# A change to a kernel

A Trainium2 kernel in raw Bass. Each change is traced through the code before it is run; then its result is given, and at the end why.

## The inputs

From the reference program:

~~~python
kernel_name = 'mk_gnn_ffn_d4_gnn_r8_0a086c'
~~~

The reference program's inputs, by name, type and shape:

~~~text
x: float32 [2500, 256]
src: int32 [42500]
dst: int32 [42500]
edge_attr_64: float32 [42500, 64]
L0_gnn_We: float32 [64, 256]
L0_gnn_be: float32 [256]
L0_gnn_W: float32 [256, 256]
L0_gnn_b: float32 [256]
L0_gnn_gamma: float32 [256]
L0_gnn_beta: float32 [256]
L0_ffn_Wr: float32 [256, 8]
L0_ffn_br: float32 [8]
L0_ffn_W1: float32 [8, 256, 256]
L0_ffn_b1: float32 [8, 256]
L0_ffn_g1: float32 [8, 256]
L0_ffn_be1: float32 [8, 256]
L0_ffn_m1: float32 [8, 256]
L0_ffn_v1: float32 [8, 256]
L0_ffn_W2: float32 [8, 256, 256]
L0_ffn_b2: float32 [8, 256]
L0_ffn_g2: float32 [8, 256]
L0_ffn_be2: float32 [8, 256]
L0_ffn_m2: float32 [8, 256]
L0_ffn_v2: float32 [8, 256]
L0_ffn_Wo: float32 [8, 256, 256]
L0_ffn_bo: float32 [8, 256]
L1_gnn_W: float32 [256, 256]
L1_ffn_router_w1: float32 [256, 128]
L1_ffn_router_b1: float32 [128]
L1_ffn_router_w2: float32 [128, 6]
L1_ffn_router_b2: float32 [6]
L1_ffn_expert_w1: float32 [6, 256, 256]
L1_ffn_expert_b1: float32 [6, 256]
L1_ffn_expert_w2: float32 [6, 256, 256]
L1_ffn_expert_b2: float32 [6, 256]
L1_ffn_expert_w3: float32 [6, 256, 256]
L1_ffn_expert_b3: float32 [6, 256]
L2_gnn_W1: float32 [256, 256]
L2_gnn_b1: float32 [256]
L2_gnn_W2: float32 [256, 256]
L2_gnn_att_src: float32 [256]
L2_gnn_att_dst: float32 [256]
L2_gnn_b2: float32 [256]
L2_ffn_W_gat: float32 [256, 16]
L2_ffn_att_src: float32 [4, 4]
L2_ffn_att_dst: float32 [4, 4]
L2_ffn_b_gat: float32 [16]
L2_ffn_ln_gamma: float32 [16]
L2_ffn_ln_beta: float32 [16]
L2_ffn_W1: float32 [4, 256, 512]
L2_ffn_b1: float32 [4, 512]
L2_ffn_W2: float32 [4, 512, 256]
L2_ffn_b2: float32 [4, 256]
L2_ffn_edge_index: int32 [2, 131072]
L3_gnn_W: float32 [256, 256]
L3_ffn_router_w: float32 [8, 256]
L3_ffn_w1: float32 [8, 256, 256]
L3_ffn_b1: float32 [8, 256]
L3_ffn_w2: float32 [8, 256, 256]
L3_ffn_b2: float32 [8, 256]
~~~

## The kernel

This version passes the check below. Parts that the changes do not touch are left out, as marked.

~~~python
from contextlib import ExitStack, contextmanager
import concourse.bass as bass
from concourse import mybir
F32 = mybir.dt.float32
I32 = mybir.dt.int32
ALU = mybir.AluOpType
ACT = mybir.ActivationFunctionType
AX = mybir.AxisListType.X
ds = bass.ds
N, D = 2500, 256
P, T = 125, 20
E1, K1 = 42500, 340
E2, K2, P2 = 131072, 1024, 128
ED = 64
CH = 500
NC = N // CH
HALF = N // 2
JH = T // 2
PAIRS = N * N
BIG = 1e30
AGG = D + 1
EPS_LN = 1e-5
EPS_BN0 = 1e-5
EPS_BN = 1e-3
NO_KEY = 8e6
RANK = 1024
GR = 4
SUPER = 4
LOCAL = 40
ACROSS = ("stage_", "cleared", "key_rows", "keys_coded", "pairs2_coded", "zeroed", "t0_stored", "rows_added", "rows_in", "rows_coded", "pairs_added",
          "pairs_coded", "pairs2_added",
          "gathered", "codes_ready", "l2j_rect", "l2j_fourth", "outs_loaded", "l3e_w", "l3e_rows", "l2h_blocks", "l2m_blocks", "l2j_at", "l3a_at", "params_loaded", "ahead_loaded", "edge_added", "sum_kept", "edge_coded")
def build(nc, a, out):
    ctx = ExitStack()
    with ctx:
        def sb(name, shape, dt=F32):
            return ctx.enter_context(nc.sbuf_tensor(name, shape, dt))
        def dram(name, shape, dt=F32):
            return nc.dram_tensor(name, shape, dt, kind="Internal").ap()
        sems, ends = {}, {}
        here = [0]
        local = [ctx.enter_context(nc.semaphore(f"local{n}")) for n in range(LOCAL)]
        assert [x.num - local[0].num for x in local] == list(range(LOCAL))
        def sem(name):
            if name.startswith(ACROSS):
                if name not in sems:
                    sems[name] = ctx.enter_context(nc.semaphore(name))
                return sems[name]
            names = sems.setdefault(here[0], [])
            if name not in names:
                names.append(name)
            return local[names.index(name)]
        X = sb("X", [P, T, D])
        Y = sb("Y", [P, 5280])
        XT = sb("XT", [128, 2, N])
        ROWS = sb("ROWS", [128, 8, N])
# ... lines 57 to 66 stand in the diff
        LG = sb("LG", [P, T, 8])
        TMP = [sb(f"TMP{i}", [P, T, 8]) for i in range(3)]
        STATS = sb("STATS", [P, T, 6])
        MEAN = sb("MEAN", [P, T])
        RSTD = sb("RSTD", [P, T])
        C20 = [sb(f"C20_{i}", [P, T]) for i in range(4)]
        DEG = sb("DEG", [P, T])
        DINV = sb("DINV", [P, T])
        ROW = sb("ROW", [P, 4, D])
        ROW16 = sb("ROW16", [P, 16])
        PARAMS = sb("PARAMS", [128, 14, 16])
        W_SMALL = sb("W_SMALL", [128, 2, 32])
        RW1, RW2 = sb("RW1", [128, 2, 128]), sb("RW2", [128, 6])
        COLS = sb("COLS", [128, 6, 16])
        PS = ctx.enter_context(nc.psum_tensor("PS", [128, 8, 512], F32))
        ZEROS = sb("ZEROS", [1, 512])
        ONES = sb("ONES", [P, 1])
        GAT = [sb(f"GAT{i}", [P, T, 4]) for i in range(8)]
        x_table = dram("x_table", [N, D])
        sums = [dram(f"sums{c}", [N + 128, AGG]) for c in range(2)]
        pairs1 = dram("pairs1", [PAIRS + 128 * SUPER, 1])
        pairs2 = [dram(f"pairs2_{c}", [PAIRS + 128 * SUPER, 1]) for c in range(2)]
        SPARES = sb("SPARES", [128, SUPER])
        def rows_of(table):
            return table[0:PAIRS, :].rearrange("(t p n) o -> t p (n o)", p=P, n=N)
        def cols_of(v):
            return v.rearrange("e (m p) -> p (e m)", p=128)
        def bcast(v, n):
            return v.partition_broadcast(n)
        def over_tiles(row):
            return row.unsqueeze(1).to_broadcast([P, T, row.shape[-1]])
        def over_last(col, n):
            return col.unsqueeze(2).to_broadcast([P, T, n])
        def hold(eng, name, value):
            eng.wait_ge(sem(name), value)
            if not isinstance(value, int):
                eng.sem_inc(sem(f"tick_{eng.engine.value}"), 1)
        class Steps:
            def __init__(self, eng, name):
                self.eng, self.name, self.base, self.k = eng, name, 0, 0
            def go(self, ins):
                ins.then_inc(sem(self.name), 1)
                self.k += 1
            def wait(self, but=0):
                hold(self.eng, self.name, self.base + (self.k - but))
            def step(self, ins):
                self.go(ins)
                self.wait()
            @contextmanager
            def loop(self, count, each):
                start = self.base + self.k
                with self.eng.Fori(0, count) as i:
                    self.base, self.k = i * each + start, 0
# ... lines 120 to 133 left out
        def spread(sp, name, dst, src):
            for lanes in LANES:
                sp.dma_start(dst[lanes], src[lanes], allow_slow_non_contiguous=True).then_inc(sem(name), 16)
        class Loads:
            def __init__(self, sp, name):
                self.sp, self.name, self.n = sp, name, 0
            def spread(self, dst, src):
                spread(self.sp, self.name, dst, src)
                self.n += LOADED
            def __call__(self, dst, src):
                self.sp.dma_start(dst, src, allow_slow_non_contiguous=True).then_inc(sem(self.name), 16)
# ... lines 145 to 227 left out
        def put_norm(dve):
            return lambda t, dst: dve.tensor_scalar(dst.unsqueeze(1), X[:, ds(t, 1), :], MEAN[:, ds(t, 1)],
                                                    RSTD[:, ds(t, 1)], ALU.subtract, ALU.mult)
        XN = ROWS[0:P, 0:3, :].rearrange("p a b -> p (a b)")[:, 0:T * D].rearrange("p (t d) -> p t d", d=D)
        ZERO = ROWS[0:P, 6:8, :].rearrange("p a b -> p (a b)")
        DSTF, KEYF, DMT = flat(WORK, 1024, K1), flat(WORK, 1024 + K1, K1), flat(WORK, 1024 + 2 * K1, K1)
        XTF = XT[:].rearrange("p b n -> p (b n)")
        K2F, K2S = ROWS[:, 5, 0:K2], ROWS[:, 5, K2:2 * K2]
        S2F, D2F = flat(XTF, 0, K2), flat(XTF, K2, K2)
        S2I, D2I = S2F.bitcast(I32), D2F.bitcast(I32)
        SRCI = flat(WORK, 0, K1).bitcast(I32)
        DSTI = flat(WORK, K1, K1).bitcast(I32)
        SRCF = flat(WORK, 2 * K1, K1)
        KMS = ROWS[0:P, 4, 1200:1200 + K1]
        BF16 = mybir.dt.bfloat16
        S1 = K1 // SUPER
        PICK = ROWS[:, 5, 2304:2368].bitcast(BF16)
        DST_ROWS = flat(WORK, 2048, 2, SUPER * P)[0:S1]
        KEY1_ROWS = flat(XTF, 3048, 3, SUPER * P)[0:S1]
        KEY2_ROWS = [flat(ROWS[:, 3, :], 0, 3, 512), flat(ROWS[:, 7, :], 700, 3, 512)]
        BEFORE2 = flat(ROWS[:, 4, :], 300, 2 * SUPER - 1, 128)
# ... lines 249 to 252 left out
        def spares_of(rows, n):
            return SPARES[0:rows].unsqueeze(1).to_broadcast([rows, n // SUPER, SUPER])
# ... lines 255 to 264 left out
        def setup_act(act):
# ... lines 266 to 271 left out
            for to, what in ((SRCI, a["src"]), (DSTI, a["dst"])):
                for lanes in LANES:
                    load(to[lanes], what.rearrange("(p k) -> p k", p=P)[lanes])
            load(S2I, a["L2_ffn_edge_index"][0].rearrange("(p k) -> p k", p=P2))
            load(D2I, a["L2_ffn_edge_index"][1].rearrange("(p k) -> p k", p=P2))
            for g, (c0, c1) in enumerate(NORM_GROUPS):
# ... lines 278 to 281 left out
                for t in range(4 * c0, 4 * c1):
                    act.activation(XN[:, t, :], X[:, t, :], ACT.Identity, bias=C20[1][:, t:t + 1],
                                   scale=RSTD[:, t:t + 1]).then_inc(sem("ln0_norm"), 1)
            for n, (to, rows, width) in enumerate(((DST_ROWS, S1, SUPER * P), (KEY1_ROWS, S1, SUPER * P),
# ... lines 286 to 289 left out
        def setup_pe(pe):
            for n, (cols, lanes, first, count) in enumerate(((DSTF, P, 0, S1), (KEYF, P, 0, S1),
# ... lines 292 to 301 left out
        def setup_dve(dve):
# ... lines 303 to 307 left out
            st.go(dve.memset(PAIR1_CNT[96:128], 0.0))
# ... lines 309 to 334 left out
            dve.scalar_tensor_tensor(KEYF[0:P], SRCF[0:P], float(N), DSTF[0:P], ALU.mult, ALU.add
# ... lines 336 to 339 left out
            st.go(dve.tensor_scalar(S2F, S2F, float(N - 1), float(N), ALU.min, ALU.mult))
            st.step(dve.tensor_scalar(K2F, D2F, float(N), NO_KEY, ALU.is_ge, ALU.mult))
# ... lines 342 to 344 left out
            st.go(dve.tensor_copy(SROW[96:128], SPARE[96:128, 0:1].to_broadcast([32, K1])))
# ... lines 346 to 350 left out
            st.go(dve.tensor_copy(by_super(PAIR1_IDX[96:128]), SPARES[96:128].unsqueeze(1)
                                  .to_broadcast([32, K1 // SUPER, SUPER])))
            st.go(dve.tensor_tensor(by_super(KMS), by_super(KEYF[0:P]), spares_of(P, K1), ALU.subtract))
# ... lines 354 to 358 left out
        NG = K1 // GR
# ... lines 360 to 364 left out
        WE = flat(ROWS[:, 5, :], 2048, D)
        SROW = flat(XTF, 4548, K1).bitcast(I32)
        CODE_R = flat(ROWS[:, 3, :], 1600, K1)
        SM = flat(ROWS[:, 3, :], 1940, K1)
        LOW = flat(ROWS[:, 4, :], 1600, P)[0:P]
        BEFORE1 = flat(XTF, 0, 2 * SUPER - 1, P)[0:P]
        JUNK_EARLY = flat(XTF, 1000, SUPER, SUPER * 128)
        JUNK_LATE = flat(ROWS[:, 3, :], 0, SUPER, SUPER * 128)
        ZP, ZL = 25, 80
        S2, LATE = K2 // SUPER, 80
# ... lines 375 to 381 left out
        def steps_of(g):
            return [(j, 2, s) for j, s in enumerate(keys_of(g))] + [(3, 1, g)]
# ... lines 384 to 392 left out
        def key_codes(dve, n, kind, s, junk, bank):
            cols, counts, before, lanes = ((KEYF, PAIR1_CNT, BEFORE1, P) if kind == 1 else
                                           (K2F, PAIR_CNT, BEFORE2, 128))
# ... lines 396 to 404 left out
        def edges_sp(sp):
# ... lines 406 to 414 left out
            def zero(table, name, at):
                sp.dma_start(table[0:PAIRS, :].rearrange("(r p q f) o -> r p q (f o)", r=ZP, p=ZL, q=5)[at],
                             ZERO[0:ZL, 0:PAIRS // (ZP * ZL) // 5].unsqueeze(1).to_broadcast([ZL, 5, PAIRS // (ZP * ZL) // 5])
# ... lines 418 to 420 left out
            for c in range(2):
                spread(sp, f"zeroed_sums{c}", sums[c][0:N, :].rearrange("(q p r) d -> p q (r d)", p=P, r=10),
                       ZERO[:, 0:10 * AGG].unsqueeze(1).to_broadcast([P, 2, 10 * AGG]))
                sp.dma_start(sums[c][N:N + 128, :].rearrange("(a p) d -> p a d", p=64),
# ... lines 425 to 439 left out
        def edges_pe(pe):
# ... lines 441 to 481 left out
            sum_of(K1 - 1)
            stage_end(pe)
        N_PARAMS = 36
        def params(eng):
            loads = [(T_W, w256("L0_gnn_W"))]
            loads += [(COLS[:, c, 0:2], a[v].rearrange("(m p) -> p m", p=128))
                      for c, v in enumerate(("L0_gnn_b", "L0_gnn_gamma", "L0_gnn_beta"))]
            loads += [(PARAMS[:, 5 * layer + q, :], cols_of(a[f"L0_ffn_{v}{layer + 1}"]))
                      for layer in (0, 1) for q, v in enumerate(("g", "be", "m", "v", "b"))]
# ... lines 491 to 496 left out
            loads += [(ROW[:, r, :], bcast(a[v], P)) for r, v in enumerate(("L2_gnn_b1", "L2_gnn_att_src",
# ... lines 498 to 500 left out
            loads += [(R16[:, q, :], bcast(a[f"L2_ffn_{v}"].rearrange("h e -> (h e)") if q < 2 else a[f"L2_ffn_{v}"], P))
                      for q, v in enumerate(("att_src", "att_dst", "b_gat", "ln_gamma", "ln_beta"))]
# ... lines 503 to 505 left out
        def edges_act(act):
# ... lines 507 to 512 left out
            for k in range(K1):
# ... lines 514 to 516 left out
                act.activation(MSG[0:P, k % 2, 0:D], PS[0:P, 2 + k % 2, 0:D], ACT.Relu).then_inc(sem("msg_ready"), 1)
                if k:
                    keep(k - 1)
            keep(K1 - 1)
            stage_end(act)
        def coded1(dve, st, g, second):
            at = slice(GR * g, GR * g + GR)
            if not second:
                return st.go(dve.scalar_tensor_tensor(KMS[:, at], PAIR1_CNT[0:P, at], float(RANK), KMS[:, at],
                                                      ALU.is_lt, ALU.mult))
            dve.tensor_tensor(PAIR1_IDX[0:P, at], KMS[:, at], SPARES[0:P], ALU.add).then_inc(sem("pairs_coded"), 1)
        def coded2(dve, st, s0, s1, second):
            at = slice(SUPER * s0, SUPER * s1)
            if not second:
                return st.go(dve.scalar_tensor_tensor(K2S[:, at], PAIR_CNT[:, at], float(RANK), K2S[:, at],
                                                      ALU.is_lt, ALU.mult))
            dve.scalar_tensor_tensor(by_super(PAIR_IDX[:, at]), by_super(K2S[:, at]), 0.0,
                                     spares_of(128, SUPER * (s1 - s0)), ALU.min, ALU.add
                                     ).then_inc(sem("pairs2_coded"), 1)
        def edges_dve(dve):
# ... lines 537 to 547 left out
            for g in range(NG):
# ... lines 549 to 567 left out
                if g == 0:
                    st.go(dve.tensor_tensor(by_super(K2S), by_super(K2F), spares_of(128, K2), ALU.subtract))
# ... lines 570 to 588 left out
        def add_pair1(pool, n):
# ... lines 590 to 593 left out
            add_pair(pool, pairs1, "pairs_added", PAIR1_IDX, PAIR1_CNT, n)
# ... lines 595 to 598 left out
        def add_pair2(pool, n):
# ... lines 600 to 604 left out
            add_pair(pool, pairs2[c], f"pairs2_added{c}", PAIR_IDX, PAIR_CNT, n)
        def edges_pool(pool):
# ... lines 607 to 633 left out
            for k in range(K1):
                add(k)
                if k + 8 < K1:
# ... lines 637 to 639 left out
                for n in range(pairs, max(0, EARLY1 * (k + 1 - FIRST1) // (K1 - FIRST1))):
# ... lines 641 to 643 left out
        O0 = flat(WORK, 0, 2, N)
        SUMS = [Y[:, 0:T * AGG], flat(ROWS[0:P].rearrange("p a b -> p (a b)"), T * D, T * AGG)]
        SUMS_T = [v.rearrange("p (t d) -> p t d", d=AGG) for v in SUMS]
        four = lambda c: slice(4 * c, 4 * c + 4)
        def gin_sp(sp):
            for c in range(2):
                sp.wait_ge(sem(f"rows_added{c}"), 16 * K1 // 2)
            for n in range(NC):
                for c in range(2):
                    spread(sp, f"gin_sums{n}", SUMS_T[c][:, four(n)],
                           sums[c][0:N, :].rearrange("(t p) d -> p t d", p=P)[:, four(n)])
# ... lines 655 to 724 left out
        def gin_act(act):
            def outs(c):
                for m in range(2):
                    n = 2 * c + m
                    act.wait_ge(sem("gin_h"), n + 1)
                    act.activation(O0[:, m, c * CH:(c + 1) * CH], PS[:, 4 + n % 4, 0:CH], ACT.Identity,
                                   bias=COLS[:, 0, m:m + 1]).then_inc(sem("gin_o"), 1)
# ... lines 732 to 742 left out
            for c in range(NC):
                for m in range(2):
                    act.activation(XT[:, m, c * CH:(c + 1) * CH], O0[:, m, c * CH:(c + 1) * CH], ACT.Relu,
                                   bias=COLS[:, 5, m:m + 1], scale=COLS[:, 3, m:m + 1]).then_inc(sem("gin_relu"), 1)
            stage_end(act)
        def pairs_pool(pool):
            pool.wait_ge(sem("zeroed2"), 16 * 2 * (ZP + 1))
            n1, n2 = EARLY1, 0
            while n1 < K1:
# ... lines 752 to 756 left out
            for n in range(n2, K2):
                add_pair2(pool, n)
            for c in range(2):
                pool.wait_ge(sem(f"pairs2_added{c}"), 16 * K2 // 2)
# ... lines 761 to 771 left out
        def experts_sp(sp, s, E, M1, names, bias, leave=None, then=None):
            three = len(names) == 3
            sp.dma_start(B_OUT[0:E], a[bias]).then_inc(sem(s + "_bo"), 16)
# ... lines 775 to 880 left out
        def experts_act(act, s, E, M1, three, func, biases, scales=None):
# ... lines 882 to 889 left out
            def nonlinear(dst, src, layer, e, m, M):
                bias = biases[layer][:, ds(e * M + m, 1)]
                scale = scales[layer][:, ds(e * M + m, 1)] if scales else 1.0
                return act.activation(dst, src, func, bias=bias, scale=scale)
# ... lines 894 to 941 left out
        E_LATE, M_LATE = 4, 4
        outs_e = dram("outs_e", [E_LATE, N, D])
        O_ST = [ROWS[0:P, 4 + b, 0:4 * D].rearrange("p (t d) -> p t d", d=D) for b in range(4)]
        OUTS = [XT[:].rearrange("p b n -> p (b n)")[0:P, 0:19 * D].rearrange("p (t d) -> p t d", d=D),
                flat(WORK, 0, T, D)[0:P]]
        OUTS += [ROWS[0:P].rearrange("p a b -> p (a b)")[:, 2 * N + q * T * D:2 * N + (q + 1) * T * D]
                 .rearrange("p (t d) -> p t d", d=D) for q in range(2)]
        OUT_LAST = ROWS[0:P].rearrange("p a b -> p (a b)")[:, 2 * N + 2 * T * D:2 * N + 2 * T * D + D]
# ... lines 950 to 953 left out
        rows4 = dram("rows4", [4, N])
        TURNED4 = flat(ROWS[:, 4, :], 1024, 4, P)
        TURN_BANK = 4
        BIAS4 = flat(ROWS[0:P, 5, :], 1024, E_LATE, D)
        def early_sp(sp, names, bias):
# ... lines 959 to 964 left out
            sp.dma_start(BIAS4.rearrange("p e d -> p (e d)"), bcast(a[bias].rearrange("e d -> (e d)"), P)
# ... lines 966 to 969 left out
            for n in range(E_LATE * NC):
                e, c = n // NC, n % NC
                sp.wait_ge(sem("l2e_copied"), 2 * n + 2)
                if n % 3 == 2 and n // 3 < 4:
                    spread(sp, "l2e_rows_in", ROWS[0:P, n // 3, :], bcast(rows4[n // 3], P))
# ... lines 975 to 981 left out
        def early_pe(pe):
# ... lines 983 to 1006 left out
            for h in range(4):
                ins = pe.transpose(PS[0:T, TURN_BANK, h * 128:h * 128 + P], GAT[0][:, :, h], IDENT[0:P, 0:P])
# ... lines 1009 to 1015 left out
        def early_act(act, func, biases):
# ... lines 1017 to 1020 left out
            for n in range(E_LATE * NC):
                e = n // NC
                for m in range(M_LATE):
                    act.wait_ge(sem("l2e_p"), n * M_LATE + m + 1)
                    act.activation(H1[:, n % 2, m, :], PS[:, m, 0:CH], func,
                                   bias=biases[:, e * M_LATE + m:e * M_LATE + m + 1]).then_inc(sem("l2e_h"), 1)
            stage_end(act)
        def early_dve(dve):
            dve.wait_ge(sem("l2e_bias"), 16)
            for n in range(E_LATE * NC):
                if n >= 4:
                    dve.wait_ge(sem(f"l2e_stored{n % 4}"), LOADED * (n // 4))
                for b in range(2):
                    dve.wait_ge(sem("l2e_y"), 2 * n + b + 1)
                    dve.tensor_tensor(O_ST[n % 4][:, 2 * b:2 * b + 2, :],
                                      PS[0:P, 6 + b, 0:2 * D].rearrange("p (t d) -> p t d", d=D),
                                      BIAS4[:, n // NC, :].unsqueeze(1).to_broadcast([P, 2, D]), ALU.add
# ... lines 1038 to 1049 left out
        ECOL = sb("ECOL", [128, 4, 16])
        GATES_T = ROWS[:, 0, :]
        B_OUT = ROWS[:, 1, 0:D]
        def softmax_dve(dve, st, s, src, dst, E):
# ... lines 1054 to 1059 left out
            st.step(dve.tensor_tensor(dst, TMP[1][:, :, 0:E], over_last(C20[1][:], E), ALU.mult))
        def exp_act(act, s, tag, dst, src, scale=1.0):
            act.wait_ge(sem(s + tag + "_in"), 1)
            act.activation(dst, src, ACT.Exp, scale=scale).then_inc(sem(s + tag + "_out"), 1)
        def first_of_max(dve, st, src, best, onehot, E):
            st.step(dve.tensor_reduce(best, src, AX, ALU.max))
            st.step(dve.tensor_tensor(TMP[1][:, :, 0:E], src, over_last(best, E), ALU.is_equal))
            st.step(dve.tensor_tensor(TMP[1][:, :, 0:E], TMP[1][:, :, 0:E],
                                      PLACE[:, 0:E].unsqueeze(1).to_broadcast([P, T, E]), ALU.mult))
            st.step(dve.tensor_reduce(C20[3][:], TMP[1][:, :, 0:E], AX, ALU.max))
            st.step(dve.tensor_tensor(onehot, TMP[1][:, :, 0:E], over_last(C20[3][:], E), ALU.is_equal))
        PLACE = sb("PLACE", [P, 8])
# ... lines 1072 to 1117 left out
        def evac_to(act, dst):
            return lambda t, ps: act.activation(dst[:, ds(t, 1), :], ps[:, 0:dst.shape[-1]].unsqueeze(1), ACT.Copy)
# ... lines 1120 to 1176 left out
        def gcn_norm_dve(dve, s, loops):
            st = stats_dve(dve, s)
            dinv_dve(dve, st, s, loops)
            turn_dve(dve, s, put_norm(dve),
                     lambda t, ps: dve.tensor_scalar(Y256[:, ds(t, 1), :], ps[:, 0:D].unsqueeze(1),
# ... lines 1182 to 1222 left out
        def l1f_norm_act(act):
            stats_act(act, "l1f")
            turn_act(act, "l1f")
            for c in range(NC):
                act.wait_ge(sem("l1f_rp"), c + 1)
                act.activation(RH[:, c % 2, :], PS[:, 2 + c % 2, 0:CH], ACT.Relu,
                               bias=COLS[:, 0, 4:5]).then_inc(sem("l1f_rh"), 1)
# ... lines 1230 to 1255 left out
        def l2b_dve(dve):
# ... lines 1257 to 1259 left out
            for q in range(2):
                st.step(dve.tensor_tensor(ATT[0:P], Y257[:, :, 0:D], over_tiles(ROW[:, 1 + q, :]), ALU.mult))
                st.step(dve.tensor_reduce(GAT[q][:, :, 0], ATT[0:P], AX, ALU.add))
# ... lines 1263 to 1270 left out
        def spread_row(pe, rows, n, bank):
            src = rows[n // NC][0]
            for j in range(4):
                t = n % NC * 4 + j
                ins = pe.matmul(PS[0:P, bank, j * P:(j + 1) * P], src[:, t:t + 1].to_broadcast([P, P]),
                                IDENT[0:P, 0:P], start=True, stop=True)
            return ins
        def keep_row(act, rows, n, bank):
            return act.activation(rows[n // NC][1][:, n % NC * CH:(n % NC + 1) * CH], PS[0:P, bank, 0:CH], ACT.Copy)
        def rows_pe(pe, s, rows):
            for n in range(len(rows) * NC):
                if n >= 8:
                    pe.wait_ge(sem(s + "_kept"), n - 7)
                spread_row(pe, rows, n, n % 8).then_inc(sem(s + "_spread"), 1)
            stage_end(pe)
        def rows_act(act, s, rows):
            for n in range(len(rows) * NC):
                act.wait_ge(sem(s + "_spread"), n + 1)
                keep_row(act, rows, n, n % 8).then_inc(sem(s + "_kept"), 1)
            stage_end(act)
        def columns(q, heads, row):
            return [(GAT[q][:, :, h], ROWS[0:P, row + h, :]) for h in range(heads)]
        HT2 = T // 2
        UNITS_N = 2 * T
        MXS = sb("MXS", [P, 80])
        MASK = [ROWS[0:P, 4 + n // 2 * 2, n % 2 * HALF:(n % 2 + 1) * HALF] for n in range(4)]
        MASK_B = [m[:, 0:HALF // 2].bitcast(mybir.dt.bfloat16) for m in MASK]
        mask_t = dram("mask_t", [T, P, N], mybir.dt.bfloat16)
        XT_FLAT = XT[:].rearrange("p b n -> p (b n)")
        BLOCKS = {1: [[flat(WORK, b * N, HT2, 2 * P)] for b in range(4)],
                  2: [[flat(v, at + c * N, HT2, 2 * P) for c in range(2)] for v, at in
                      ((WORK, 0), (WORK, 2 * N), (XT_FLAT, 0))]}
        def unit_of(n):
            return n // 4 * 2 + n % 2, n // 2 % 2
        def nbmax_load(sp, s, tables, m):
            bufs = BLOCKS[len(tables)]
            r, g = m // 2, m % 2
            for table, to in zip(tables, bufs[m % len(bufs)]):
                spread(sp, f"{s}_blocks{m % len(bufs)}", to,
                       table[0:PAIRS, :].rearrange("(t p n) o -> p t (n o)", p=P, n=N)
# ... lines 1311 to 1333 left out
                m, b = n // 2, n % 2
                if b == 0:
                    pe.wait_ge(sem(f"{s}_blocks{m % len(bufs)}"), LOADED * n_tables * (m // len(bufs) + 1))
                if n >= 2:
                    pe.wait_ge(sem(s + "_mask"), 2 * (n - 1))
                for j in range(HT2):
                    for c in range(n_tables):
                        ins = pe.matmul(PS[0:P, 3 * b + j // 4, j % 4 * P:(j % 4 + 1) * P],
                                        bufs[m % len(bufs)][c][0:P, j, b * P:(b + 1) * P], IDENT[0:P, 0:P],
                                        start=c == 0, stop=c == n_tables - 1)
                ins.then_inc(sem(s + "_turned"), 1)
            stage_end(pe)
        def maxima_of(n, heads):
            return heads * (n + 1) + 2 * (n // 4) + max(0, n % 4 - 1)
        def nbmax_act(act, s, heads, masks, kept):
            for n in range(UNITS_N):
                b = 3 * (n % 2)
                act.wait_ge(sem(s + "_turned"), n + 1)
                if n >= 4:
                    act.wait_ge(sem(s + "_steps"), maxima_of(n - 4, heads))
                    if kept:
                        act.wait_ge(sem(f"{s}_kept{n % 4}"), LOADED * (n // 4))
                for to, blocks in ((masks[n % 4][:, 0:2 * CH].rearrange("p (c n) -> p c n", n=CH), PS[0:P, b:b + 2, 0:CH]),
                                   (masks[n % 4][:, 2 * CH:HALF], PS[0:P, b + 2, 0:HALF - 2 * CH])):
                    act.activation(to, blocks, ACT.Relu, bias=CONST[0:P, 0:1], scale=-BIG
                                   ).then_inc(sem(s + "_mask"), 1)
            stage_end(act)
        def nbmax_dve(dve, s, heads, masks):
            st = Steps(dve, s + "_steps")
            for n in range(UNITS_N):
                t, g = unit_of(n)
                at = lambda g: (n // 4 % 2 * 4 + g * 2 + n % 2) * heads
                dve.wait_ge(sem(s + "_mask"), 2 * n + 2)
                for h in range(heads):
                    if st.k >= 2:
                        st.wait(but=1)
                    junk = ROWS[0:P, 5, st.k % 2 * HALF:(st.k % 2 + 1) * HALF]
                    st.go(dve.tensor_tensor_reduce(junk, ROWS[0:P, h, g * HALF:(g + 1) * HALF], masks[n % 4], 1.0, -BIG,
                                                   ALU.subtract, ALU.max, MXS[:, at(g) + h:at(g) + h + 1]))
                if g:
                    st.wait()
                    st.go(dve.tensor_tensor(GAT[2][:, t, 0:heads], MXS[:, at(0):at(0) + heads],
                                            MXS[:, at(1):at(1) + heads], ALU.max))
                assert st.k == maxima_of(n, heads)
            st.wait()
            stage_end(dve)
        def shifts_dve(dve, s, heads):
            st = Steps(dve, s + "_steps")
            src, dst, mx, r1, r2, own, src02, tmp = (g[:, :, 0:heads] for g in GAT)
            st.step(dve.tensor_tensor(mx, mx, src, ALU.max))
            st.step(dve.tensor_tensor(mx, mx, dst, ALU.add))
            st.step(dve.scalar_tensor_tensor(mx, mx, 0.2, mx, ALU.mult, ALU.max))
            st.go(dve.tensor_tensor(r1, dst, mx, ALU.subtract))
# ... lines 1387 to 1392 stand in the diff
            st.step(dve.scalar_tensor_tensor(tmp, tmp, 0.2, tmp, ALU.mult, ALU.max))
            st.step(dve.tensor_tensor(tmp, tmp, mx, ALU.subtract))
            dve.sem_inc(sem(s + "_own_in"), 1)
            scaled_dve(dve, st, heads)
            dve.wait_ge(sem(s + "_own_out"), 1)
            stage_end(dve)
        def scaled_dve(dve, st, heads):
            st.step(dve.tensor_scalar(GAT[2][:, :, 0:heads], GAT[0][:, :, 0:heads], 0.8, None, ALU.mult))
        def shifts_act(act, s, heads):
            exp_act(act, s, "_own", GAT[5][:, :, 0:heads], GAT[7][:, :, 0:heads])
            stage_end(act)
        def shift_rows(heads):
            return columns(3, heads, 0) + columns(4, heads, 4)
        THIRDS = ((0, 7), (7, 7), (14, 6))
        def acc(out_, lhsT, rhs, pe):
            return pe.matmul(out_, lhsT, rhs, start=False, stop=False, skip_group_check=True)
        UNITS = 4
        C_IN = [flat(WORK, u * 7 * P, 7 * P) for u in range(UNITS)]
        C_E = [flat(WORK, (UNITS + u) * 7 * P, 7 * P)[0:P] for u in range(UNITS)]
        def l2c_sp(sp):
            for h, (t0, tn) in enumerate(THIRDS):
                with sp.Fori(0, T // UNITS) as i:
                    for u in range(UNITS):
                        hold(sp, "l2c_prob", i * UNITS + (h * T + u + 1))
                        spread(sp, f"l2c_at{u}", C_IN[u][:, 0:tn * P],
                               rows_of(pairs1)[ds(i * UNITS + u, 1), :, t0 * P:(t0 + tn) * P]
                               .rearrange("t p n -> p (t n)"))
            stage_end(sp)
        def l2c_act(act):
            for h, (t0, tn) in enumerate(THIRDS):
                with act.Fori(0, T // UNITS) as i:
                    for u in range(UNITS):
                        hold(act, "l2c_score", i * UNITS + (h * T + u + 1))
                        e = C_E[u][:, 0:tn * P]
                        act.activation(e, e, ACT.Exp, bias=GAT[6][:, ds(i * UNITS + u, 1), 0]
                                       ).then_inc(sem("l2c_exp"), 1)
            stage_end(act)
        def l2c_dve(dve):
            st = Steps(dve, "l2c_steps")
            after = l2c_after(dve)
            dve.sem_inc(sem("l2c_prob"), UNITS)
            for h, (t0, tn) in enumerate(THIRDS):
                w, cols = slice(0, tn * P), slice(t0 * P, (t0 + tn) * P)
                def score(i, u):
                    hold(dve, "l2c_used", i * UNITS + (h * T + u + 1))
                    dve.scalar_tensor_tensor(C_E[u % UNITS][:, w], ROWS[0:P, 0, cols],
                                             GAT[2][:, ds(i * UNITS + u, 1) if not isinstance(i, int)
                                                    else slice(i * UNITS + u, i * UNITS + u + 1), 0],
                                             ROWS[0:P, 4, cols], ALU.add, ALU.max).then_inc(sem("l2c_score"), 1)
                def prob(i, u):
                    hold(dve, "l2c_exp", i * UNITS + (h * T + u + 1))
                    hold(dve, f"l2c_at{u}", i * LOADED + (h * T // UNITS + 1) * LOADED)
                    dve.scalar_tensor_tensor(C_E[u][:, w], C_E[u][:, w], 1.0, C_IN[u][0:P, w], ALU.min, ALU.mult
# ... lines 1446 to 1462 left out
        def l2c_pe(pe):
            pe.sem_inc(sem("l2c_used"), UNITS)
            for h, (t0, tn) in enumerate(THIRDS):
                if h:
                    pe.wait_ge(sem("l2c_taken"), h)
                zero_banks(pe, range(7))
                with pe.Fori(0, T // UNITS) as i:
                    for u in range(UNITS):
                        hold(pe, "l2c_prob", i * UNITS + (h * T + u + UNITS + 1))
                        for j in range(tn):
                            ins = acc(PS[0:P, j, 0:AGG], C_E[u][:, j * P:(j + 1) * P],
                                      Y257[:, ds(i * UNITS + u, 1), :], pe)
                        ins.then_inc(sem("l2c_used"), 1)
                zero_banks(pe, range(7), "l2c_half")
            stage_end(pe)
        def l2c_after(dve):
            def after(st, h):
                t0, tn = THIRDS[h]
                own = GAT[5][:, t0:t0 + tn, 0]
                st.step(dve.tensor_tensor(C20[0][:, 0:tn], PS[0:P, 0:tn, D], own, ALU.add))
                st.step(dve.tensor_scalar(C20[0][:, 0:tn], C20[0][:, 0:tn], 1e-16, None, ALU.add))
                st.step(dve.reciprocal(C20[1][:, 0:tn], C20[0][:, 0:tn]))
                v = [flat(ROWS[:, 2, :], j * D, D)[0:P] for j in range(tn)]
                for j in range(tn):
                    st.go(dve.scalar_tensor_tensor(v[j], Y257[:, t0 + j, 0:D], GAT[5][:, t0 + j, 0:1],
                                                   PS[0:P, j, 0:D], ALU.mult, ALU.add))
                st.wait()
                for j in range(tn):
                    st.go(dve.scalar_tensor_tensor(v[j], v[j], C20[1][:, j:j + 1], ROW[:, 3, :], ALU.mult, ALU.add))
                st.wait()
                for j in range(tn):
                    st.go(dve.scalar_tensor_tensor(X[:, t0 + j, :], v[j], 0.0, X[:, t0 + j, :], ALU.max, ALU.add))
            return after
        HG = flat(Y, 4120, T, 16)
        HT16 = flat(Y, 4440, T, 16)
        VALUES = Y[:, 0:T * 4 * 32].rearrange("p (t h e) -> p t h e", h=4, e=32)
        S5 = Y[:, 4800:4800 + T * 20].rearrange("p (t h e) -> p t h e", h=4, e=5)
        R16 = sb("R16", [P, 5, 16])
        def heads_of(v):
            return v.rearrange("p t (h e) -> p t h e", e=4)
        def l2f_norm_dve(dve):
            st = stats_dve(dve, "l2f")
            turn_dve(dve, "l2f", put_norm(dve))
            dve.wait_ge(sem("l2f_out"), T)
            for q in range(2):
                st.step(dve.tensor_tensor(HT16, HG, over_tiles(R16[:, q, :]), ALU.mult))
                st.step(dve.tensor_reduce(GAT[q][:], heads_of(HT16), AX, ALU.add))
            st.step(dve.memset(VALUES, 0.0))
            st.go(dve.tensor_copy(VALUES[:, :, :, 0:4], heads_of(HG)))
            st.go(dve.memset(VALUES[:, :, :, 4:5], 1.0))
            st.wait()
            stage_end(dve)
        def l2f_norm_act(act):
            stats_act(act, "l2f")
            turn_act(act, "l2f", evac_to(act, HG))
            stage_end(act)
        J_IN = [[flat(WORK, (2 * u + c) * CH, CH) for c in range(2)] for u in range(3)]
# ... lines 1520 to 1526 stand in the diff
        def row_of(r):
            return r % J_ROWS * NC + r // J_ROWS
        def l2j_load(sp, n):
            c, t = n // T, n % T
            for table, to in zip(pairs2, J_IN[n % 3]):
                spread(sp, f"l2j_at{n % 3}", to, rows_of(table)[t:t + 1, :, c * CH:(c + 1) * CH]
                       .rearrange("t p n -> p (t n)"))
        def l2j_sp(sp):
            for n in range(3, NC * T):
                if n == T:
                    outs_ahead(sp)
                sp.wait_ge(sem("l2j_counted"), n - 2)
                l2j_load(sp, n)
            stage_end(sp)
        def l2j_pe(pe):
            def count(n):
                pe.wait_ge(sem(f"l2j_at{n % 3}"), 2 * LOADED * (n // 3 + 1))
                if n >= 2:
                    pe.wait_ge(sem("l2j_prob"), n - 1)
                for q in range(2):
                    ins = pe.matmul(PS[0:P, COUNT_BANKS[n % 2], 0:CH], IDENT[0:P, 0:P], J_IN[n % 3][q][0:P],
                                    start=q == 0, stop=q == 1)
                ins.then_inc(sem("l2j_counted"), 1)
            def values(n):
                c, t = n // T, n % T
                pe.wait_ge(sem("l2j_prob"), n + 1)
                if t == 0 and c >= 2:
                    pe.wait_ge(sem("l2j_kept"), c - 1)
                for h in range(4):
                    ins = pe.matmul(PS[32 * h:32 * h + 32, OUT_BANKS[c % 2], 0:CH], VALUES[:, t, h, :],
                                    J_E[n % 3][:, h, :], start=t == 0, stop=t == T - 1, skip_group_check=True)
                ins.then_inc(sem("l2j_used"), 1)
            def back(c):
                pe.wait_ge(sem("l2j_kept"), c + 1)
                if c:
                    pe.wait_ge(sem("l2j_taken"), c)
                for j in range(4):
                    ins = pe.transpose(PS[0:P, BACK_BANK, j * 128:(j + 1) * 128], J_OUT[:, j * P:(j + 1) * P], IDENT[:])
                ins.then_inc(sem("l2j_back"), 1)
# ... lines 1566 to 1572 stand in the diff
            for n in range(NC * T):
                if n + 1 < NC * T:
                    count(n + 1)
                if n >= T and n % T == 3:
                    back(n // T - 1)
                if row_at(n):
                    row(row_at(n))
                values(n)
            back(NC - 1)
            stage_end(pe)
        def l2j_act(act):
            def keep(c):
                act.wait_ge(sem("l2j_used"), T * (c + 1))
                if c:
                    act.wait_ge(sem("l2j_back"), c)
                act.activation(J_OUT, PS[:, OUT_BANKS[c % 2], 0:CH], ACT.Copy).then_inc(sem("l2j_kept"), 1)
            def take(c):
                act.wait_ge(sem("l2j_back"), c + 1)
                act.activation(S5[:, 4 * c:4 * c + 4], PS[0:P, BACK_BANK, :]
                               .rearrange("p (j h e) -> p j h e", h=4, e=32)[:, :, :, 0:5], ACT.Copy
                               ).then_inc(sem("l2j_taken"), 1)
            def rectify(n):
                c, t = n // T, n % T
# ... lines 1596 to 1606 stand in the diff
            for n in range(NC * T):
                c, t = n // T, n % T
# ... lines 1609 to 1618 stand in the diff
                    row(row_at(n - ROW_LAG))
                if c and t == 1:
                    keep(c - 1)
                if c and t == 4:
                    take(c - 1)
            keep(NC - 1)
            take(NC - 1)
            stage_end(act)
# ... lines 1627 to 1635 stand in the diff
                if n >= 3:
                    dve.wait_ge(sem("l2j_used"), n - 2)
# ... lines 1638 to 1644 stand in the diff
                dve.wait_ge(sem("l2j_exp"), 4 * n + 4)
                dve.wait_ge(sem("l2j_counted"), n + 1)
                dve.scalar_tensor_tensor(J_E[n % 3], J_E[n % 3], 1.0,
                                         PS[0:P, COUNT_BANKS[n % 2], 0:CH].unsqueeze(1).to_broadcast([P, 4, CH]),
                                         ALU.min, ALU.mult).then_inc(sem("l2j_prob"), 1)
            score(0)
            for n in range(NC * T):
                if n + 1 < NC * T:
                    score(n + 1)
                prob(n)
            stage_end(dve)
        def scores_dve(dve):
            st = Steps(dve, "l2s_steps")
            own = GAT[5][:]
            w = heads_of(HT16)
            spread = lambda v: v.unsqueeze(3).to_broadcast([P, T, 4, 4])
            st.step(dve.tensor_tensor(w, heads_of(HG), spread(own), ALU.mult))
            st.step(dve.tensor_tensor(w, w, S5[:, :, :, 0:4], ALU.add))
            st.step(dve.tensor_tensor(GAT[3][:], S5[:, :, :, 4], own, ALU.add))
            st.step(dve.tensor_scalar(GAT[3][:], GAT[3][:], 1e-16, None, ALU.add))
            st.step(dve.reciprocal(GAT[4][:], GAT[3][:]))
            st.step(dve.tensor_tensor(w, w, spread(GAT[4][:]), ALU.mult))
            st.step(dve.tensor_tensor(HT16, HT16, over_tiles(R16[:, 2, :]), ALU.add))
            st.step(dve.tensor_reduce(C20[0][:], HT16, AX, ALU.add))
            st.step(dve.tensor_scalar(C20[0][:], C20[0][:], 1.0 / 16, None, ALU.mult))
            st.step(dve.tensor_tensor(HT16, HT16, over_last(C20[0][:], 16), ALU.subtract))
            st.step(dve.tensor_tensor(HG, HT16, HT16, ALU.mult))
            st.step(dve.tensor_reduce(C20[1][:], HG, AX, ALU.add))
            st.step(dve.tensor_scalar(C20[1][:], C20[1][:], 1.0 / 16, EPS_LN, ALU.mult, ALU.add))
            dve.sem_inc(sem("l2s_in"), 1)
            dve.wait_ge(sem("l2s_out"), 1)
            st.step(dve.reciprocal(C20[3][:], C20[2][:]))
            st.step(dve.tensor_tensor(HT16, HT16, over_last(C20[3][:], 16), ALU.mult))
            st.step(dve.tensor_tensor(HT16, HT16, over_tiles(R16[:, 3, :]), ALU.mult))
            st.step(dve.tensor_tensor(HT16, HT16, over_tiles(R16[:, 4, :]), ALU.add))
            st.step(dve.tensor_reduce(LG[:, :, 0:4], HT16.rearrange("p t (h e) -> p t e h", e=4), AX, ALU.add))
            st.step(dve.tensor_scalar(LG[:, :, 0:4], LG[:, :, 0:4], 0.25, None, ALU.mult))
            top2_dve(dve, st, "l2s", LG[:, :, 0:4], 4, False)
            stage_end(dve)
        def scores_act(act):
            act.wait_ge(sem("l2s_in"), 1)
            act.activation(C20[2][:], C20[1][:], ACT.Sqrt).then_inc(sem("l2s_out"), 1)
            top2_act(act, "l2s")
            stage_end(act)
        H, DH = 8, 32
        G4 = H // 2
        HT = ROWS[:, 0:2, :]
        NEG_ROW = ROWS[:, 2, :].bitcast(BF16).rearrange("p (m n) -> p m n", m=2)
        ONES_B, NIDENT_B, IDENT_B = (ROWS[:, 3, 64 * q:64 * q + 64].bitcast(BF16) for q in range(3))
        ONES_32 = ROWS[0:P, 3, 192:192 + DH]
        MASK_IN = [flat(WORK, u * (N // 2), N // 2).bitcast(BF16) for u in range(4)]
        MX3 = G
        NEGS = sb("NEGS", [P, 96 + T * H * 3], BF16)
# ... lines 1698 to 1777 left out
        def l3_norm_act(act):
            for c in range(NC):
# ... lines 1780 to 1783 left out
                for t in range(4 * c, 4 * c + 4):
                    if t >= 8:
                        act.wait_ge(sem("l3g_turned"), t - 7)
                    act.activation(NORM_IN[:, t % 8, :], X[:, t, :], ACT.Identity, bias=C20[1][:, t:t + 1],
# ... lines 1788 to 1921 left out
        def l3_att_pe(pe):
# ... lines 1923 to 1943 left out
            def back(k):
                banks_free(pe, 2 * ((k + 1) * T + BACK_AT) + k)
                pe.wait_ge(sem("l3a_kept"), 2 * (k + 1))
                for b, v in enumerate((O3, R3)):
# ... lines 1948 to 1981 left out
        def l3_att_dve(dve):
            st = Steps(dve, "l3a_steps")
            def add(k):
# ... lines 1985 to 1990 left out
                st.step(dve.tensor_tensor(B3.rearrange("p (q e) -> p q e", e=DH),
                                          PS[0:P, b, :].rearrange("p (q e) -> p q e", e=DH),
                                          Q3.unsqueeze(2).to_broadcast([P, 16, DH]), ALU.mult))
# ... lines 1994 to 1996 left out
            for n in range(2 * NC * T):
# ... lines 1998 to 2001 left out
                for q in (2 * n, 2 * n + 1):
                    dve.wait_ge(sem("l3a_exp"), q + 1)
                    dve.scalar_tensor_tensor(E3[q % 8], E3[q % 8], 1.0,
                                             A3[n % 4][0:P].unsqueeze(1).to_broadcast([P, 2, CH]), ALU.min, ALU.mult
# ... lines 2006 to 2027 left out
        BIAS8 = flat(ROWS[0:P, 4, :], 0, 8, D)
# ... lines 2029 to 2077 left out
        def _(sp):
# ... lines 2079 to 2090 left out
            sp.wait_ge(sem("pairs_added"), 16 * K1)
# ... lines 2092 to 2105 left out
            for c in range(2):
                sp.wait_ge(sem(f"pairs2_added{c}"), 16 * K2 // 2)
# ... lines 2108 to 2130 left out
        def _(act):
# ... lines 2132 to 2136 left out
            experts_act(act, "l0e", 8, 2, True, ACT.Relu, [ECOL[:, 0], ECOL[:, 2]], [ECOL[:, 1], ECOL[:, 3]])
# ... lines 2138 to 2140 left out
            experts_act(act, "l1e", 6, 2, True, ACT.Relu, [PARAMS[:, 10], PARAMS[:, 11]])
# ... lines 2142 to 2147 left out
            rows_act(act, "l2q", shift_rows(1))
# ... lines 2149 to 2194 left out
        def _(pe):
# ... lines 2196 to 2211 left out
            rows_pe(pe, "l2q", shift_rows(1))
# ... lines 2213 to 2225 left out
def layout(inputs):
    import numpy as np
    arrays = {k: np.ascontiguousarray(v) for k, v in inputs.items()}
    arrays["edge_t"] = np.ascontiguousarray(
        np.asarray(arrays.pop("edge_attr_64")).reshape(P, K1, ED).transpose(2, 1, 0).reshape(ED, E1))
# ... lines 2231 to 2233 left out
    before = np.arange(128)
    arrays["tri"] = (1 + RANK * (before[None, :] < before[:, None])).astype(np.float32)
    arrays["spare"] = np.stack([N + before, PAIRS + before], 1).astype(np.float32)
    arrays["place"] = np.tile(np.arange(8, 0, -1, dtype=np.float32), (P, 1))
    return arrays
def kernel(**inputs):
# ... lines 2240 to 2246 left out
    out = nc.dram_tensor("out", (N, D), F32, kind="ExternalOutput").ap()
# ... lines 2248 to 2250 left out
~~~

## The check

Each version is built for the chip and then run in the instruction-level simulator with its race detector on. The run must end, and the outputs must be finite and agree with the reference within bounds. A version can fail by a data race, a semaphore race, a deadlock, NaN or inf, wrong values, a read of memory that it has not written, or a refusal by the build. The simulator fills memory that was never written with NaN and refuses most reads of bytes that still belong to an earlier tile.

## Change 1, to the kernel above

~~~diff
--- before.py
+++ after.py
@@ -57,10 +57,9 @@
         WORK = sb("WORK", [128, 10240])
         IDENT = sb("IDENT", [128, 128])
         TRI = sb("TRI", [128, 128])
-        PAIR_IDX = sb("PAIR_IDX", [P2, K2], I32)
-        PAIR_CNT = sb("PAIR_CNT", [P2, K2])
-        PAIR1_IDX = sb("PAIR1_IDX", [128, K1], I32)
-        PAIR1_CNT = sb("PAIR1_CNT", [128, K1])
+        PAIR = sb("PAIR", [128, 2 * K2 + 2 * K1])
+        PAIR_IDX, PAIR_CNT = PAIR[:, 0:K2].bitcast(I32), PAIR[:, K2:2 * K2]
+        PAIR1_IDX, PAIR1_CNT = PAIR[:, 2 * K2:2 * K2 + K1].bitcast(I32), PAIR[:, 2 * K2 + K1:2 * K2 + 2 * K1]
         SPARE = sb("SPARE", [128, 2])
         CONST = sb("CONST", [128, 2])
         G = sb("G", [P, T, 8])
@@ -1387,6 +1386,7 @@
             if heads == 4:
                 st.wait()
                 st.go(dve.tensor_scalar(r1[:, :, 3:4], dst[:, :, 3:4], 0.8, None, ALU.mult))
+                st.go(dve.tensor_scalar(C20[3][:].unsqueeze(2), dst[:, :, 2:3], 0.8, None, ALU.mult))
             st.go(dve.scalar_tensor_tensor(r2, dst, 0.2, mx, ALU.mult, ALU.subtract))
             st.go(dve.tensor_scalar(src02, src, 0.2, None, ALU.mult))
             st.step(dve.tensor_tensor(tmp, src, dst, ALU.add))
@@ -1520,7 +1520,14 @@
         J_E = [flat(WORK, 6 * CH + u * 4 * CH, 4, CH)[0:P] for u in range(3)]
         J_OUT = flat(WORK, 18 * CH, CH)
         COUNT_BANKS, OUT_BANKS, BACK_BANK, ROW_BANK = (0, 1), (2, 3), 4, 5
-        J_ROWS, ROW_LAG = 8, 3
+        J_ROWS, ROW_LAG = 9, 3
+        ROW_THIRD = PAIR[0:P, 0:N]
+        def attention_rows():
+            return shift_rows(4) + [(C20[3][:], ROW_THIRD)]
+        def rectified(n):
+            return (3,) if n % 2 else (2, 3)
+        def rectified_before(n):
+            return n + (n + 1) // 2
         def row_at(n):
             c, t = n // T + 1, n % T
             return c * J_ROWS + t // 2 if n >= 0 and t % 2 == 0 and t // 2 < J_ROWS and c < NC else None
@@ -1566,7 +1573,7 @@
             def row(r):
                 if r >= 3:
                     pe.wait_ge(sem("l2j_row"), r - 2)
-                spread_row(pe, shift_rows(4), row_of(r), ROW_BANK + r % 3).then_inc(sem("l2j_spread"), 1)
+                spread_row(pe, attention_rows(), row_of(r), ROW_BANK + r % 3).then_inc(sem("l2j_spread"), 1)
             for r in range(J_ROWS):
                 row(r)
             count(0)
@@ -1596,11 +1603,13 @@
                 if n >= 3:
                     act.wait_ge(sem("l2j_used"), n - 2)
                 act.wait_ge(sem("l2j_row"), J_ROWS * (c + 1))
-                act.activation(J_E[n % 3][:, 3, :], ROWS[0:P, 3, c * CH:(c + 1) * CH], ACT.Relu,
-                               bias=GAT[2][:, t, 3:4]).then_inc(sem("l2j_rect"), 1)
+                for h in rectified(n):
+                    row = ROWS[0:P, 3, :] if h == 3 else ROW_THIRD
+                    act.activation(J_E[n % 3][:, h, :], row[:, c * CH:(c + 1) * CH], ACT.Relu,
+                                   bias=GAT[2][:, t, h:h + 1]).then_inc(sem("l2j_rect"), 1)
             def row(r):
                 act.wait_ge(sem("l2j_spread"), r + 1)
-                keep_row(act, shift_rows(4), row_of(r), ROW_BANK + r % 3).then_inc(sem("l2j_row"), 1)
+                keep_row(act, attention_rows(), row_of(r), ROW_BANK + r % 3).then_inc(sem("l2j_row"), 1)
             for r in range(J_ROWS):
                 row(r)
             rectify(0)
@@ -1609,10 +1618,10 @@
                 for h in range(4):
                     if h == 3 and n + 1 < NC * T:
                         rectify(n + 1)
-                    if h == 3:
-                        act.wait_ge(sem("l2j_fourth"), n + 1)
+                    if h in rectified(n):
+                        act.wait_ge(sem("l2j_fourth"), rectified_before(n) + rectified(n).index(h) + 1)
                     else:
-                        act.wait_ge(sem("l2j_score"), 3 * n + h + 1)
+                        act.wait_ge(sem("l2j_score"), 4 * n - rectified_before(n) + h + 1)
                     act.activation(J_E[n % 3][:, h, :], J_E[n % 3][:, h, :], ACT.Exp, bias=GAT[6][:, t, h:h + 1]
                                    ).then_inc(sem("l2j_exp"), 1)
                 if row_at(n - ROW_LAG):
@@ -1627,9 +1636,10 @@
         def l2j_pool(pool):
             for n in range(NC * T):
                 c = n // T
-                pool.wait_ge(sem("l2j_rect"), n + 1)
-                pool.tensor_tensor(J_E[n % 3][:, 3, :], J_E[n % 3][:, 3, :], ROWS[0:P, 7, c * CH:(c + 1) * CH], ALU.add
-                                   ).then_inc(sem("l2j_fourth"), 1)
+                for i, h in enumerate(rectified(n)):
+                    pool.wait_ge(sem("l2j_rect"), rectified_before(n) + i + 1)
+                    pool.tensor_tensor(J_E[n % 3][:, h, :], J_E[n % 3][:, h, :], ROWS[0:P, 4 + h, c * CH:(c + 1) * CH],
+                                       ALU.add).then_inc(sem("l2j_fourth"), 1)
         def l2j_dve(dve):
             def score(n):
                 c, t = n // T, n % T
@@ -1638,7 +1648,7 @@
                 if t == 0:
                     dve.wait_ge(sem("l2j_row"), J_ROWS * (c + 1))
                 cols = slice(c * CH, (c + 1) * CH)
-                for h in range(3):
+                for h in range(4 - len(rectified(n))):
                     dve.scalar_tensor_tensor(J_E[n % 3][:, h, :], ROWS[0:P, h, cols], GAT[2][:, t, h:h + 1],
                                              ROWS[0:P, 4 + h, cols], ALU.add, ALU.max).then_inc(sem("l2j_score"), 1)
             def prob(n):
~~~

### Trace

1. Hunks in order.
 - Four pair buffers become slices of one SBUF tensor `PAIR` `[128, 2*K2 + 2*K1]`, with bitcast on the index slices.
 - `shifts_dve` gains a write of `C20[3]` from `dst[:, :, 2:3]` when `heads == 4`.
 - `J_ROWS` goes from 8 to 9 and `ROW_LAG` stays 3; `ROW_THIRD = PAIR[0:P, 0:N]`, `attention_rows`, `rectified` and `rectified_before` appear.
 - PE `row` spreads from `attention_rows()` into banks 5..7.
 - ACT `rectify` writes head 3, and head 2 as well when n is even, incrementing `l2j_rect`; ACT `row` keeps nine rows per chunk.
 - The ACT exponent waits on `l2j_fourth` and `l2j_score` take new counts.
 - Pool adds one or two heads per n; DVE scores two or three.

2. Space and bounds of `PAIR`. The columns are 2*1024 + 2*340 = 2728, the same total as 1024 + 1024 + 340 + 340, so SBUF does not grow. `PAIR_IDX` is 0..1023, `PAIR_CNT` 1024..2047, `PAIR1_IDX` 2048..2387 and `PAIR1_CNT` 2388..2727. `ROW_THIRD` takes 0..2499 and stays inside. Offsets are multiples of 4 bytes and I32 has the width of F32. Closed.

3. Does `ROW_THIRD` overwrite indices that a scatter still reads? The sp block has `sp.wait_ge(sem("pairs_added"), 16 * K1)` and, for each c, `sp.wait_ge(sem(f"pairs2_added{c}"), 16 * K2 // 2)`, which count every scatter's completion. The tables `pairs2` must be complete before the `l2j_load` reads of the same stage, and `pairs_pool` waits for them too. The stage order between those waits and the first `keep_row` lies in left-out lines. The printed lines show no conflict.

4. Value of the new row. For heads 0..2 the DVE forms max(r1 + 0.8 src, r2), with r1 = dst − mx and r2 = 0.2 dst − mx. The difference of the two arguments is 0.8 dst + 0.8 src. Head 2 on even n now has `C20[3]` = 0.8 dst spread to `ROW_THIRD`, Relu with bias `GAT[2][:, t, 2]` = 0.8 src, then `ROWS[.., 6, ..]` = r2 added. The identity max(a, b) = relu(a − b) + b holds. Row 2 in `ROWS` is still needed for odd n and is still spread. The printed `shifts_dve` tail does not rewrite `C20[3]`, and its following `st.step` waits cover the new `st.go`.

5. Counts of `rectified_before`. n=0 gives 0, n=1 gives 2, n=2 gives 3, n=3 gives 5, and n=99 gives 99 + 50 = 149. The last n, 99, is odd and adds one, making 150 = 50*2 + 50. The DVE adds 4 − len: 2, 3, 2, 3. The score base 4n − rb is 0, 2, 5, 7 for n = 0..3, in agreement. At n=1, h=0 the wait is 3, the first score of n=1. `l2j_fourth` for n=1, h=3 is 2 + 0 + 1 = 3, Pool's third add. Pool waits for `l2j_rect` 1, 2, 3 in the order in which ACT writes. These close.

6. Is `rectify(n + 1)` early enough for head 2? It is issued at h == 3 of iteration n, before head 2 of n+1 is exponentiated, and its slot (n+1) % 3 is guarded by `l2j_used >= n − 1`. On even n Pool touches heads 2 and 3 while DVE scores 0 and 1, so these slices are disjoint. Engine legality holds: Pool reads SBUF only, and ACT reads PSUM for `keep_row`.

7. Row schedule on PE. `row_of(r)` = r % 9 * 5 + r // 9. r=0 gives row 0 chunk 0, r=8 gives 40, row 8 chunk 0, which is `attention_rows()[8]`. r=44 gives 8*5 + 4 = 44, row 8 chunk 4. `row_at(n)` for chunk 0 yields t = 0, 2, ..., 16 and r = 9..17. The bank is 5 + r % 3, with `l2j_row >= r − 2` guarding reuse. PE issues row 17 at n=16 after `l2j_row >= 15`.

8. Row schedule on ACT. Before the loop `row(0)`..`row(8)` bring `l2j_row` to 9, then `rectify(0)` waits for 9: met. In the loop, at the end of iteration n, `if row_at(n - ROW_LAG): row(row_at(n - ROW_LAG))` runs. n=3 keeps r=9, n=5 keeps 10, n=7 11, n=9 12, n=11 13, n=13 14, n=15 15, n=17 16 and n=19 17. Since n − 3 = 16 is the last even t under 18, the last row of chunk 1 is kept at n=19. After iteration 17 `l2j_row` is 17; after iteration 19 it would be 18.

9. When does the next chunk's first use ask for them? Inside iteration n the head loop does `if h == 3 and n + 1 < NC * T: rectify(n + 1)`. At n=19 this is `rectify(20)`, with c = 20 // 20 = 1, and the context line `act.wait_ge(sem("l2j_row"), J_ROWS * (c + 1))` asks for 9*2 = 18. It stands at function level, not under `if n >= 3`, so it is unconditional. The value is 17 at that point, because `row(17)` sits after the head loop of the same iteration 19.

10. Can another engine supply the eighteenth increment? The only `then_inc(sem("l2j_row"), 1)` is in ACT's own `row`. PE and DVE only wait on it. ACT's stream blocks at the wait, and the Trainium skill describes each engine as one instruction stream with its own program counter, so nothing behind the wait is issued. The increment lies behind it in that stream.

11. Comparison with eight rows. Then t // 2 < 8 ends at t=14, kept at n=17, so `l2j_row` is 16 when `rectify(20)` asks for 8*2 = 16. The ninth row with the unchanged lag of 3 pushes the last keep from n=17 to n=19, past the wait. The suspicion ends in a failure.

12. The rest of the stage. DVE's `score(20)` also waits for 18 rows and stops. Pool waits for `l2j_rect >= 31`, which never comes, and PE stalls on `l2j_prob`. All engines of the stage stop near n=19..20.

13. Weighing. The aliasing of `PAIR` depends on unseen stage order and shows no conflict in print; counts and arithmetic agree. The self-wait of ACT at `rectify(20)` occurs on every schedule, independent of timing and data, and precedes any output. The forecast is a hang in the l2j stage.

Verdict before the run: it deadlocks (chance of passing: 2 in 100).

### Result

The version deadlocked.

~~~text
DeadlockException: Deadlock detected!
simulate(): machine quiescent with 42 timeline(s) still parked — deadlock:
  core 0 I-10712: parked on SemWait { wait: SyncWait { sync_type: semaphore, id: 194, ant_name: Some("l2j_rect"), wait_mode: sem_ge_imm, wait_value: Some(31), wait_reg: None }, receive_overhead_ns: 35 }
  core 0 I-15139: parked on SemWait { wait: SyncWait { sync_type: semaphore, id: 102, ant_name: Some("local2"), wait_mode: sem_ge_imm, wait_value: Some(18), wait_reg: None }, receive_overhead_ns: 8 }
[cut]
~~~

## Trying a fix

Steps 8 to 10 found this: `local2` parked at 18 is likely `l2j_row`, and `l2j_rect` at 31 is Pool behind `rectify(20)`, as step 12 has it. The message is cut. Row 17 has to be kept before the wait of `rectify(20)` in iteration 19, and a smaller `ROW_LAG` does that.

~~~diff
--- before.py
+++ after.py
@@ -1521,5 +1521,5 @@
         J_OUT = flat(WORK, 18 * CH, CH)
         COUNT_BANKS, OUT_BANKS, BACK_BANK, ROW_BANK = (0, 1), (2, 3), 4, 5
-        J_ROWS, ROW_LAG = 9, 3
+        J_ROWS, ROW_LAG = 9, 2
         ROW_THIRD = PAIR[0:P, 0:N]
         def attention_rows():
~~~

Row 17 is now kept at the end of iteration 18, so `l2j_row` is 18 before `rectify(20)`. PE spreads that row at its n=16 after `l2j_prob` reaches 16, which needs nothing behind the ACT keep. Bank reuse only gets easier, and `keep`, `take` and `back` close no cycle. What remains is a fault that the deadlock hid, above all an unseen use of `C20[3]` or `PAIR` between the stages. Chance of passing: 88 in 100.

The patched version passed the check.

The run confirms that keeping row 17 one iteration earlier ends the deadlock, and no second fault shows in the simulator; the patched version was not run on a chip. The patch cures the fault and keeps all nine rows. It gives up one iteration of slack between PE's spread and ACT's keep. By the code, ACT could instead keep lag 3 and run its `row` call ahead of the head loop of the iteration; this was not run.

## Why change 1 failed

A wait can be met only by increments that do not stand behind it in the stream that must supply them. The rule comes from the code's semaphores and issue order. Before the change the wait on `l2j_row` in `rectify(20)` was safe because eight rows ended at t = 14, kept in iteration 17. A chip would hang too (not run): the Trainium skill's page "Debugging Trainium Hangs" lists unsatisfiable semaphore waits as a cause.

The trace in hindsight. The forecast was right, by the real cause. Steps 8 and 9 decided it, step 10 closed the way out and step 11 showed why eight rows passed. Step 12 foresaw Pool's parked wait. Step 3 rested on left-out stage order; the patched version keeps the same `PAIR` aliasing and passes the simulator, which settles that doubt for the check only. The trace named no second fault, and none appeared.

To carry over. When a change adds items to a software-pipelined schedule with a fixed lag, recompute the iteration in which the last item is produced and compare it with the prefetching wait for the next chunk, in the same engine's issue order.
